# A change to a kernel

A Trainium2 kernel in raw Bass. Each change is traced through the code before it is run; then its result is given, and at the end why.

## The inputs

From the reference program:

~~~python
kernel_name = 'mk_gnn_resnorm_d2_gnn_r64_ab9b79'
~~~

The reference program's inputs, by name, type and shape:

~~~text
x: float32 [100000, 64]
src: int32 [50000]
dst: int32 [50000]
edge_attr_64: float32 [50000, 64]
edge_weight: float32 [50000]
edge_weight_n2: float32 [50000]
L0_gnn_W1: float32 [128, 128]
L0_gnn_b1: float32 [128]
L0_gnn_W2: float32 [128, 64]
L0_gnn_b2: float32 [64]
L1_gnn_Wq: float32 [4, 16, 16]
L1_gnn_Wk: float32 [4, 16, 16]
L1_gnn_Wv: float32 [4, 16, 16]
~~~

## The kernel

This version passes the check below.

~~~python
from contextlib import ExitStack
import concourse.bass as bass
from concourse import mybir
F32 = mybir.dt.float32
BF16 = mybir.dt.bfloat16
I32 = mybir.dt.int32
ALU = mybir.AluOpType
ACT = mybir.ActivationFunctionType
AX_X = mybir.AxisListType.X
P = 128
G = 4
C = 10
GROUPS = [(0, 4), (4, 4), (8, 2)]
EPS = 1e-5
def build(nc, x, src, dst, edge_attr, edge_w, edge_w2, W1, b1, W2, b2, Wq, Wk, Wv, out):
    N, F = x.shape
    E = edge_attr.shape[0]
    HID = W1.shape[1]
    HEADS, FH, _ = Wq.shape
    SB = E // P // G
    T = SB * G
    TF = E // P - T
    TL = T + TF
    TAIL = E - P * TL
    assert 0 < TF < G and 0 < TAIL < P
    CHUNKS = N // P // (2 * C) * 2
    COLS = CHUNKS * C
    REST = (N - P * COLS) // C
    assert REST * C == N - P * COLS and 0 < REST <= 32 and CHUNKS % 4 == 2
    SPARE = G * P
    CF = C * F
    agg_src = nc.dram_tensor("agg_src", (N + SPARE, F), F32).ap()
    agg_dst = nc.dram_tensor("agg_dst", (N + SPARE, F), F32).ap()
    agg = [agg_src, agg_dst]
    x1 = nc.dram_tensor("x1", (N, F), F32).ap()
    acc = nc.dram_tensor("acc", (N + SPARE, F), F32).ap()
    def main_nodes(a):
        return a[0:P * COLS, :].rearrange("(p j) f -> p (j f)", p=P)
    def rest_nodes(a):
        return a[P * COLS:N, :].rearrange("(p j) f -> p (j f)", p=REST)
    def is_rest(q):
        return isinstance(q, int) and q == CHUNKS
    def rows(q):
        return REST if is_rest(q) else P
    def chunk_of(a, q):
        return rest_nodes(a) if is_rest(q) else main_nodes(a)[:, bass.ds(q * CF, CF)]
    def is_tail(k):
        return isinstance(k, int) and k == SB
    def tiles(k):
        return TF + 1 if is_tail(k) else G
    def cols(table, k):
        return table[:, T:TL + 1] if is_tail(k) else table[:, bass.ds(k * G, G)]
    ZR = 16
    ZW = (N + SPARE) * F // P // ZR
    assert ZW * P * ZR == (N + SPARE) * F and ZW >= G * F
    with ExitStack() as ctx:
        def sb(name, shape, dt=F32):
            return ctx.enter_context(nc.sbuf_tensor(name, shape, dt))
        def sem(name):
            return ctx.enter_context(nc.semaphore(name))
        def slots_of(make, name, *args, slots=2):
            return [make(f"{name}{n}", *args) for n in range(slots)]
        def for_chains(make, name, *args, slots=2):
            return [slots_of(make, f"{name}{c}_", *args, slots=slots) for c in "sd"]
        zeros = sb("zeros", [P, ZW])
        ident = sb("ident", [P, P])
        earlier = sb("earlier", [P, G * P])
        w1 = sb("w1", [2 * F, HID])
        w2 = sb("w2", [HID, F])
        b1c = sb("b1c", [HID, 1])
        b2r = sb("b2r", [P, F])
        wqkv = sb("wqkv", [F, 3 * F])
        eps = sb("eps", [P, 1])
        idx_i = [sb("src_i", [P, TL + 1], I32), sb("dst_i", [P, TL + 1], I32)]
        idx_f = [sb("src_f", [P, TL + 1]), sb("dst_f", [P, TL + 1])]
        to_spare = [sb("src_spare", [P, TL + 1]), sb("dst_spare", [P, TL + 1])]
        spare_i = sb("spare_i", [P, G], I32)
        spare_f = sb("spare_f", [P, G])
        ew = sb("ew", [P, TL + 1])
        ew2 = sb("ew2", [P, TL + 1])
        weight = sb("weight", [P, TL + 1])
        attr = slots_of(sb, "attr", [P, G * F])
        col = for_chains(sb, "col", [P, G], slots=4)
        same = for_chains(sb, "same", [P, G * G * P], BF16)
        parts = slots_of(sb, "parts", [P, 3, G * F], BF16)
        left = slots_of(sb, "left", [P, G * F])
        rank = for_chains(sb, "rank", [P, G])
        move = for_chains(sb, "move", [P, G], slots=4)
        target = for_chains(sb, "target", [P, G], I32, slots=4)
        pay = for_chains(sb, "pay", [P, G * F], slots=4)
        gidx = slots_of(sb, "gidx", [P, G], I32, slots=4)
        xg = slots_of(sb, "xg", [P, G * F], slots=4)
        xgT = slots_of(sb, "xgT", [F, G * P])
        k_sb = slots_of(sb, "k_sb", [P, G * F])
        qk = slots_of(sb, "qk", [P, G * F])
        alpha = slots_of(sb, "alpha", [P, G * HEADS])
        alpha_w = slots_of(sb, "alpha_w", [P, G * HEADS])
        msg = slots_of(sb, "msg", [P, G * F])
        x_in = slots_of(sb, "x_in", [P, CF], slots=4)
        as_in = slots_of(sb, "as_in", [P, CF], slots=4)
        ad_in = slots_of(sb, "ad_in", [P, CF], slots=4)
        xa = slots_of(sb, "xa", [P, C * 2 * F])
        xb = slots_of(sb, "xb", [P, CF], slots=4)
        xaT = slots_of(sb, "xaT", [2 * F, 4 * P])
        hT = slots_of(sb, "hT", [HID, 4 * P])
        res = slots_of(sb, "res", [P, CF])
        dev = slots_of(sb, "dev", [P, CF], slots=4)
        sq = slots_of(sb, "sq", [P, CF])
        total = slots_of(sb, "total", [P, C])
        sqsum = slots_of(sb, "sqsum", [P, C])
        std = slots_of(sb, "std", [P, C])
        rstd = slots_of(sb, "rstd", [P, C])
        y_out = slots_of(sb, "y_out", [P, CF], slots=4)
        pairs = [ctx.enter_context(nc.psum_tensor(f"pair{b}", [P, 1024], F32)) for b in range(4)]
        banks = [pairs[b // 2][:, b % 2 * 512:b % 2 * 512 + 512] for b in range(8)]
        row_ps = [[banks[0], banks[1]], [banks[2], banks[3]]]
        sum_ps = [[banks[4], banks[5]], [banks[6], banks[7]]]
        QKV = 256
        qkv_ps = [pairs[1][:, 0:G * QKV].rearrange("p (g f) -> p g f", f=QKV),
                  pairs[3][:, 0:G * QKV].rearrange("p (g f) -> p g f", f=QKV)]
        xgT_ps = [pairs[1][0:F, 0:G * P], pairs[3][0:F, 0:G * P]]
        xaT_ps = banks[0:2]
        h_ps = banks[2:4]
        y_ps = [banks[4:6], banks[6:8]]
        HALF = C // 2
        S = {name: sem(name) for name in (
            "zero_made zeroed dense_consts idx_loaded filled ident_made mask_made spare_made table_step tables_made "
            "wqkv_zero wqkv_loaded eps_made "
            "a_x_copied a_prepped a_turned a_turn_sb a_h a_h_sb a_y a_res a_sum a_dev a_sq a_sqsum a_std a_rstd a_out "
            "attr_high attr_left attr_mid attr_split msg_high msg_left msg_mid msg_split "
            "m_gidx m_turned m_turn_sb m_qkv m_k_sb m_qk m_alpha m_alpha_w m_msg "
            "f_sum f_dev f_sq f_sqsum f_std f_rstd f_out").split()}
        attr_in = slots_of(sem, "attr_in")
        a_in = slots_of(sem, "a_in", slots=4)
        a_stored = slots_of(sem, "a_stored", slots=4)
        m_got = slots_of(sem, "m_got")
        f_in = slots_of(sem, "f_in", slots=4)
        f_stored = slots_of(sem, "f_stored", slots=4)
        chain = [{n: sem(f"{n}_{c}") for n in
                  ("col", "row", "same", "moved", "target", "sum", "pay", "scatter", "landed")}
                 for c in ("s1", "d1", "s2")]
        block = ctx.enter_context(nc.Block())
        def at(i, off):
            return 4 * i + off, off % 2, 2 * i + off // 2
        def exists(step, last):
            return not isinstance(step, int) or 0 <= step <= last
        def reuse(eng, semaphore, count):
            if not isinstance(count, int) or count > 0:
                eng.wait_ge(semaphore, count)
        def v3(tile, n, inner=F):
            return tile.rearrange("p (c f) -> p c f", f=inner)
        @block.sync
        def _(sp):
            for table, a in ((idx_i[0], src), (idx_i[1], dst), (ew, edge_w), (ew2, edge_w2)):
                for n, lo, hi in ((P, 0, T), (P, T, TL), (TAIL, TL, TL + 1)):
                    sp.dma_start(table[0:n, lo:hi], a[P * lo:P * lo + n * (hi - lo)].rearrange(
                        "(p t) -> p t", p=n)).then_inc(S["idx_loaded"], 16)
            sp.wait_ge(S["zero_made"], 1)
            for a in agg:
                sp.dma_start(a.rearrange("n f -> (n f)").rearrange("(p r w) -> p r w", p=P, r=ZR),
                             zeros[:, :].unsqueeze(1).to_broadcast([P, ZR, ZW])).then_inc(S["zeroed"], 16)
            sp.dma_start(acc[N:N + SPARE, :].rearrange("(p g) f -> p (g f)", p=P),
                         zeros[:, 0:G * F]).then_inc(S["zeroed"], 16)
            sp.dma_start(w1[:, :], W1).then_inc(S["dense_consts"], 16)
            sp.dma_start(w2[:, :], W2).then_inc(S["dense_consts"], 16)
            sp.dma_start(b1c[:, :], b1.rearrange("(h o) -> h o", o=1)).then_inc(S["dense_consts"], 16)
            sp.dma_start(b2r[:, :], b2.rearrange("(o f) -> o f", o=1).to_broadcast([P, F])).then_inc(S["dense_consts"], 16)
            sp.wait_ge(S["wqkv_zero"], 1)
            for n, w in enumerate((Wq, Wk, Wv)):
                for h in range(HEADS):
                    sp.dma_start(wqkv[h * FH:(h + 1) * FH, n * F + h * FH:n * F + (h + 1) * FH],
                                 w[h]).then_inc(S["wqkv_loaded"], 16)
            attr_main = edge_attr[0:P * T, :].rearrange("(p t) f -> p (t f)", p=P)
            def load_attr(i, off):
                k, s, _ = at(i, off)
                reuse(sp, S["attr_split"], k - 1)
                if is_tail(k):
                    sp.dma_start(attr[s][:, 0:TF * F], edge_attr[P * T:P * TL, :].rearrange(
                        "(p t) f -> p (t f)", p=P)).then_inc(attr_in[s], 16)
                    sp.dma_start(attr[s][0:TAIL, TF * F:(TF + 1) * F], edge_attr[P * TL:E, :]).then_inc(attr_in[s], 16)
                else:
                    sp.dma_start(attr[s][:, :], attr_main[:, bass.ds(k * G * F, G * F)]).then_inc(attr_in[s], 16)
            for n in range(4):
                load_attr(0, n)
            with sp.Fori(1, SB // 4) as i:
                for n in range(4):
                    load_attr(i, n)
            for k in range(SB // 4 * 4, SB + 1):
                load_attr(0, k)
            sp.wait_ge(chain[0]["scatter"], 16 * (TL + 1))
            sp.wait_ge(chain[1]["scatter"], 16 * (TL + 1))
            def load_nodes(i, off):
                q, s, _ = at(i, off)
                reuse(sp, S["a_x_copied"], q - 3)
                reuse(sp, S["a_prepped"], q - 3)
                for tile, a in ((x_in, x), (as_in, agg_src), (ad_in, agg_dst)):
                    sp.dma_start(tile[off % 4][0:rows(q), :], chunk_of(a, q)).then_inc(a_in[off % 4], 16)
            for n in range(8):
                load_nodes(0, n)
            with sp.Fori(2, CHUNKS // 4) as i:
                for n in range(4):
                    load_nodes(i, n)
            for q in range(CHUNKS // 4 * 4, CHUNKS + 1):
                load_nodes(0, q)
            sp.wait_ge(chain[2]["scatter"], 16 * (TL + 1))
            def load_acc(i, off):
                q, s, _ = at(i, off)
                reuse(sp, S["f_dev"], q - 3)
                sp.dma_start(x_in[off % 4][0:rows(q), :], chunk_of(acc, q)).then_inc(f_in[off % 4], 16)
            for n in range(8):
                load_acc(0, n)
            with sp.Fori(2, CHUNKS // 4) as i:
                for n in range(4):
                    load_acc(i, n)
            for q in range(CHUNKS // 4 * 4, CHUNKS + 1):
                load_acc(0, q)
            for s in range(4):
                sp.wait_ge(f_stored[s], 16 * ((CHUNKS - s) // 4 + 1))
        @block.gpsimd
        def _(pool):
            nc.gpsimd.memset(ident[:, :], 0.0).then_inc(S["filled"], 1)
            nc.gpsimd.memset(earlier[:, :], 1.0).then_inc(S["filled"], 1)
            pool.wait_ge(S["filled"], 2)
            nc.gpsimd.affine_select(out=ident[:, :], in_=ident[:, :], compare_op=ALU.not_equal, fill=1.0, base=0,
                                    pattern=[[-1, P]], channel_multiplier=1).then_inc(S["ident_made"], 1)
            own = earlier[:, (G - 1) * P:G * P]
            nc.gpsimd.affine_select(out=own, in_=own, compare_op=ALU.is_ge, fill=0.0, base=0,
                                    pattern=[[-1, P]], channel_multiplier=1).then_inc(S["mask_made"], 1)
            nc.gpsimd.iota(spare_i[:, :], pattern=[[P, G]], base=N, channel_multiplier=1).then_inc(S["spare_made"], 1)
            def scatter(ch, dest, c, i, off):
                k, s, _ = at(i, off)
                sm = chain[ch]
                pool.wait_ge(sm["pay"], k + 1)
                if not isinstance(k, int) or k > 0:
                    pool.wait_ge(sm["scatter"], 16 * G * k)
                    pool.sem_inc(sm["landed"], 1)
                for g in range(tiles(k)):
                    nc.gpsimd.indirect_dma_start(
                        dest[:, :], bass.IndirectOffsetOnAxis(ap=target[c][off % 4][:, g:g + 1], axis=0),
                        pay[c][off % 4][:, g * F:(g + 1) * F], None, compute_op=ALU.add).then_inc(sm["scatter"], 16)
            def sums_step(i, off):
                for c in (0, 1):
                    scatter(c, agg[c], c, i, off)
            pool.wait_ge(S["zeroed"], 48)
            for n in range(4):
                sums_step(0, n)
            with pool.Fori(1, SB // 4) as i:
                for n in range(4):
                    sums_step(i, n)
            for k in range(SB // 4 * 4, SB + 1):
                sums_step(0, k)
            def prep(i, off):
                q, s, m = at(i, off)
                n = rows(q)
                pool.wait_ge(a_in[off % 4], 48 * (i + off // 4 + 1))
                reuse(pool, S["a_turned"], 3 * (q - 1))
                nc.gpsimd.tensor_tensor(xa[s][0:n, :].rearrange("p (c f) -> p c f", c=C)[:, :, F:2 * F],
                                        v3(as_in[off % 4][0:n, :], n), v3(ad_in[off % 4][0:n, :], n), ALU.add)
                reuse(pool, S["a_res"], q - 3)
                nc.gpsimd.tensor_tensor(v3(xb[off % 4][0:n, :], n), v3(x_in[off % 4][0:n, :], n),
                                        b2r[0:n, :].unsqueeze(1).to_broadcast([n, C, F]),
                                        ALU.add).then_inc(S["a_prepped"], 1)
            def scale(pre, stored, per_store, i, off):
                q, s, m = at(i, off)
                n = rows(q)
                pool.wait_ge(S[pre + "rstd"], q + 1)
                reuse(pool, stored[off % 4], per_store * (i + off // 4))
                nc.gpsimd.tensor_tensor(v3(y_out[off % 4][0:n, :], n), v3(dev[off % 4][0:n, :], n),
                                        rstd[s][0:n, :].unsqueeze(2).to_broadcast([n, C, F]),
                                        ALU.mult).then_inc(S[pre + "out"], 1)
            def dense_step(i, off):
                if exists(at(i, off)[0], CHUNKS):
                    prep(i, off)
                if exists(at(i, off - 3)[0], CHUNKS):
                    scale("a_", a_stored, 32, i, off - 3)
            pool.wait_ge(S["dense_consts"], 64)
            for n in range(8):
                dense_step(0, n)
            with pool.Fori(2, CHUNKS // 4) as i:
                for n in range(4):
                    dense_step(i, n)
            for q in range(CHUNKS // 4 * 4, CHUNKS + 4):
                dense_step(0, q)
            def gather(i, off):
                k, s, m = at(i, off)
                for g in range(tiles(k)):
                    n = TAIL if is_tail(k) and g == TF else P
                    nc.gpsimd.indirect_dma_start(
                        xg[off % 4][0:n, g * F:(g + 1) * F], None, x1[:, :],
                        bass.IndirectOffsetOnAxis(ap=gidx[off % 4][0:n, g:g + 1], axis=0)).then_inc(m_got[s], 16)
            def attend_step(i, off):
                k = at(i, off)[0]
                if exists(k, SB):
                    pool.wait_ge(S["m_gidx"], k + 1)
                if exists(at(i, off - 3)[0], SB):
                    scatter(2, acc, 0, i, off - 3)
                if exists(k, SB):
                    gather(i, off)
            for s in range(4):
                pool.wait_ge(a_stored[s], 32 * ((CHUNKS - s) // 4 + 1))
            for n in range(4):
                attend_step(0, n)
            with pool.Fori(1, SB // 4) as i:
                for n in range(4):
                    attend_step(i, n)
            for k in range(SB // 4 * 4, SB + 4):
                attend_step(0, k)
            def last_step(i, off):
                if exists(at(i, off - 2)[0], CHUNKS):
                    scale("f_", f_stored, 16, i, off - 2)
            for n in range(2, 8):
                last_step(0, n)
            with pool.Fori(2, CHUNKS // 4) as i:
                for n in range(4):
                    last_step(i, n)
            for q in range(CHUNKS // 4 * 4, CHUNKS + 3):
                last_step(0, q)
        @block.scalar
        def _(act):
            def stage_col(ch, c, i, off):
                k, s, _ = at(i, off)
                reuse(act, chain[ch]["target"], k - 3)
                nc.scalar.copy(col[c][off % 4][:, 0:tiles(k)], cols(idx_f[c], k)).then_inc(chain[ch]["col"], 1)
            def copy_pay(ch, c, i, off):
                k, s, _ = at(i, off)
                act.wait_ge(chain[ch]["sum"], k + 1)
                act.wait_ge(chain[ch]["target"], k + 1)
                reuse(act, chain[ch]["landed"], k - 3)
                w = tiles(k) * F
                nc.scalar.copy(pay[c][off % 4][:, 0:w], sum_ps[c][s][:, 0:w]).then_inc(chain[ch]["pay"], 1)
            def sums_step(i, off):
                for c in (0, 1):
                    if exists(at(i, off)[0], SB):
                        stage_col(c, c, i, off)
                for c in (0, 1):
                    if exists(at(i, off - 1)[0], SB):
                        copy_pay(c, c, i, off - 1)
            act.wait_ge(S["tables_made"], 1)
            for n in range(4):
                sums_step(0, n)
            with act.Fori(1, SB // 4) as i:
                for n in range(4):
                    sums_step(i, n)
            for k in range(SB // 4 * 4, SB + 2):
                sums_step(0, k)
            def copy_turned(i, n3):
                q, g, u = 4 * i + n3 // 3, n3 % 3, n3 % 2
                w = GROUPS[g][1] * rows(q)
                act.wait_ge(S["a_turned"], 3 * q + g + 1)
                reuse(act, S["a_h"], 3 * q + g - 1)
                nc.scalar.copy(xaT[u][:, 0:w], xaT_ps[u][:, 0:w]).then_inc(S["a_turn_sb"], 1)
            def relu(i, n3):
                q, g, u = 4 * i + n3 // 3, n3 % 3, n3 % 2
                if not exists(q, CHUNKS):
                    return
                w = GROUPS[g][1] * rows(q)
                act.wait_ge(S["a_h"], 3 * q + g + 1)
                reuse(act, S["a_y"], 3 * q + g - 1)
                nc.scalar.activation(hT[u][:, 0:w], h_ps[u][:, 0:w], ACT.Relu,
                                     bias=b1c[:, 0:1]).then_inc(S["a_h_sb"], 1)
            def square(pre, i, off):
                q, s, _ = at(i, off)
                if not exists(q, CHUNKS):
                    return
                n = rows(q)
                act.wait_ge(S[pre + "dev"], q + 1)
                reuse(act, S[pre + "sqsum"], q - 1)
                nc.scalar.activation(sq[s][0:n, :], dev[off % 4][0:n, :], ACT.Square).then_inc(S[pre + "sq"], 1)
            def root(pre, i, off):
                q, s, _ = at(i, off)
                if not exists(q, CHUNKS):
                    return
                n = rows(q)
                act.wait_ge(S[pre + "sqsum"], q + 1)
                reuse(act, S[pre + "rstd"], q - 1)
                nc.scalar.activation(std[s][0:n, :], sqsum[s][0:n, :], ACT.Sqrt, scale=1.0 / F,
                                     bias=eps[0:n, 0:1]).then_inc(S[pre + "std"], 1)
            def store(pre, dests, stored, i, off):
                q, s, _ = at(i, off)
                if not exists(q, CHUNKS):
                    return
                act.wait_ge(S[pre + "out"], q + 1)
                for dest in dests:
                    act.dma_start(chunk_of(dest, q), y_out[off % 4][0:rows(q), :]).then_inc(stored[off % 4], 16)
            def dense_step(i, off):
                here = exists(at(i, off)[0], CHUNKS)
                for g in range(3):
                    if here:
                        copy_turned(i, 3 * off + g)
                    relu(i, 3 * off + g - 1)
                    if g == 0:
                        square("a_", i, off - 2)
                root("a_", i, off - 2)
                store("a_", (x1, acc), a_stored, i, off - 3)
            act.wait_ge(S["dense_consts"], 64)
            act.wait_ge(S["eps_made"], 1)
            for n in range(8):
                dense_step(0, n)
            with act.Fori(2, CHUNKS // 4) as i:
                for n in range(4):
                    dense_step(i, n)
            for q in range(CHUNKS // 4 * 4, CHUNKS + 4):
                dense_step(0, q)
            def stage_gather(i, off):
                k, s, m = at(i, off)
                reuse(act, m_got[s], 16 * G * m)
                reuse(act, S["m_turned"], k - 3)
                nc.scalar.copy(gidx[off % 4][:, 0:tiles(k)], cols(idx_f[1], k)).then_inc(S["m_gidx"], 1)
            def copy_edges(i, off):
                k, s, _ = at(i, off)
                w = tiles(k)
                act.wait_ge(S["m_turned"], k + 1)
                reuse(act, S["m_qkv"], k - 1)
                nc.scalar.copy(xgT[s][:, 0:w * P], xgT_ps[s][:, 0:w * P]).then_inc(S["m_turn_sb"], 1)
                act.wait_ge(S["m_qkv"], k + 1)
                reuse(act, S["m_qk"], k - 1)
                nc.scalar.copy(v3(k_sb[s][:, 0:w * F], P), qkv_ps[s][:, 0:w, F:2 * F]).then_inc(S["m_k_sb"], 1)
            def attend_step(i, off):
                if exists(at(i, off)[0], SB):
                    stage_col(2, 0, i, off)
                if exists(at(i, off + 2)[0], SB):
                    stage_gather(i, off + 2)
                if exists(at(i, off)[0], SB):
                    copy_edges(i, off)
                if exists(at(i, off - 1)[0], SB):
                    copy_pay(2, 0, i, off - 1)
            stage_gather(0, 0)
            stage_gather(0, 1)
            for n in range(4):
                attend_step(0, n)
            with act.Fori(1, SB // 4 - 1) as i:
                for n in range(4):
                    attend_step(i, n)
            for k in range(SB // 4 * 4 - 4, SB + 2):
                attend_step(0, k)
            def last_step(i, off):
                root("f_", i, off - 1)
                square("f_", i, off)
                store("f_", (out,), f_stored, i, off - 2)
            for n in range(8):
                last_step(0, n)
            with act.Fori(2, CHUNKS // 4) as i:
                for n in range(4):
                    last_step(i, n)
            for q in range(CHUNKS // 4 * 4, CHUNKS + 3):
                last_step(0, q)
        @block.tensor
        def _(pe):
            def turn_cols(ch, c, i, off):
                k, s, _ = at(i, off)
                pe.wait_ge(chain[ch]["col"], k + 1)
                reuse(pe, chain[ch]["same"], k - 1)
                for g in range(tiles(k)):
                    last = nc.tensor.transpose(row_ps[c][s][:, g * P:(g + 1) * P],
                                               col[c][off % 4][:, g:g + 1].to_broadcast([P, P]), ident[:, :])
                last.then_inc(chain[ch]["row"], 1)
            def sum_same(ch, c, i, off):
                k, s, _ = at(i, off)
                pe.wait_ge(chain[ch]["same"], k + 1)
                reuse(pe, chain[ch]["pay"], k - 1)
                for a in range(tiles(k)):
                    for b in range(a, tiles(k)):
                        at_b = b * G * P + a * P
                        for part in range(3):
                            last = nc.tensor.matmul(sum_ps[c][s][:, a * F:(a + 1) * F],
                                                    same[c][s][:, at_b:at_b + P],
                                                    parts[s][:, part, b * F:(b + 1) * F],
                                                    start=(b == a and part == 0),
                                                    stop=(b == tiles(k) - 1 and part == 2))
                last.then_inc(chain[ch]["sum"], 1)
            def sums_step(i, off):
                for c in (0, 1):
                    if exists(at(i, off)[0], SB):
                        turn_cols(c, c, i, off)
                if exists(at(i, off - 1)[0], SB):
                    pe.wait_ge(S["attr_split"], at(i, off - 1)[0] + 1)
                    for c in (0, 1):
                        sum_same(c, c, i, off - 1)
            pe.wait_ge(S["ident_made"], 1)
            for n in range(4):
                sums_step(0, n)
            with pe.Fori(1, SB // 4) as i:
                for n in range(4):
                    sums_step(i, n)
            for k in range(SB // 4 * 4, SB + 2):
                sums_step(0, k)
            def turn_nodes(i, n3):
                q, g, u = 4 * i + n3 // 3, n3 % 3, n3 % 2
                if not exists(q, CHUNKS):
                    return
                s, n = (n3 // 3) % 2, rows(q)
                if g == 0:
                    pe.wait_ge(S["a_x_copied"], q + 1)
                    pe.wait_ge(S["a_prepped"], q + 1)
                reuse(pe, S["a_turn_sb"], 3 * q + g - 1)
                c0, nc_ = GROUPS[g]
                for c in range(nc_):
                    last = nc.tensor.transpose(xaT_ps[u][:, c * n:(c + 1) * n],
                                               xa[s][0:n, (c0 + c) * 2 * F:(c0 + c + 1) * 2 * F], ident[0:n, 0:n])
                last.then_inc(S["a_turned"], 1)
            def hidden(i, n3):
                q, g, u = 4 * i + n3 // 3, n3 % 3, n3 % 2
                if not exists(q, CHUNKS):
                    return
                w = GROUPS[g][1] * rows(q)
                pe.wait_ge(S["a_turn_sb"], 3 * q + g + 1)
                reuse(pe, S["a_h_sb"], 3 * q + g - 1)
                nc.tensor.matmul(h_ps[u][:, 0:w], w1[:, :], xaT[u][:, 0:w], start=True,
                                 stop=True).then_inc(S["a_h"], 1)
            def project(i, n3):
                q, g, u = 4 * i + n3 // 3, n3 % 3, n3 % 2
                if not exists(q, CHUNKS):
                    return
                s, n = (n3 // 3) % 2, rows(q)
                pe.wait_ge(S["a_h_sb"], 3 * q + g + 1)
                if g == 0:
                    reuse(pe, S["a_res"], q - 1)
                c0, nc_ = GROUPS[g]
                for c in range(nc_):
                    half, at_c = (c0 + c) // HALF, (c0 + c) % HALF * F
                    last = nc.tensor.matmul(y_ps[s][half][0:n, at_c:at_c + F], hT[u][:, c * n:(c + 1) * n],
                                            w2[:, :], start=True, stop=True)
                last.then_inc(S["a_y"], 1)
            def dense_step(i, off):
                for g in range(3):
                    turn_nodes(i, 3 * off + g)
                    hidden(i, 3 * off + g - 1)
                    project(i, 3 * off + g - 2)
            pe.wait_ge(S["dense_consts"], 64)
            for n in range(8):
                dense_step(0, n)
            with pe.Fori(2, CHUNKS // 4) as i:
                for n in range(4):
                    dense_step(i, n)
            for q in range(CHUNKS // 4 * 4, CHUNKS + 2):
                dense_step(0, q)
            def turn_edges(i, off):
                k, s, m = at(i, off)
                for g in range(tiles(k)):
                    last = nc.tensor.transpose(xgT_ps[s][:, g * P:(g + 1) * P], xg[off % 4][:, g * F:(g + 1) * F],
                                               ident[:, :])
                last.then_inc(S["m_turned"], 1)
            def project_edges(i, off):
                k, s, m = at(i, off)
                pe.wait_ge(S["m_turn_sb"], k + 1)
                for g in range(tiles(k)):
                    last = nc.tensor.matmul(qkv_ps[s][:, g, 0:3 * F], xgT[s][:, g * P:(g + 1) * P], wqkv[:, :],
                                            start=True, stop=True)
                last.then_inc(S["m_qkv"], 1)
            def attend_step(i, off):
                k, s, m = at(i, off)
                if exists(k, SB):
                    pe.wait_ge(m_got[s], 16 * G * m + 16 * tiles(k))
                    reuse(pe, S["m_msg"], k - 1)
                    turn_cols(2, 0, i, off)
                    turn_edges(i, off)
                if exists(at(i, off - 1)[0], SB):
                    pe.wait_ge(S["msg_split"], at(i, off - 1)[0] + 1)
                    sum_same(2, 0, i, off - 1)
                if exists(k, SB):
                    project_edges(i, off)
            pe.wait_ge(S["wqkv_loaded"], 16 * 3 * HEADS)
            for n in range(4):
                attend_step(0, n)
            with pe.Fori(1, SB // 4) as i:
                for n in range(4):
                    attend_step(i, n)
            for k in range(SB // 4 * 4, SB + 2):
                attend_step(0, k)
        @block.vector
        def _(dve):
            nc.vector.memset(zeros[:, :], 0.0).then_inc(S["zero_made"], 1)
            nc.vector.memset(wqkv[:, :], 0.0).then_inc(S["wqkv_zero"], 1)
            nc.vector.memset(eps[:, :], EPS).then_inc(S["eps_made"], 1)
            nc.vector.memset(weight[:, TL:TL + 1], 0.0)
            dve.wait_ge(S["spare_made"], 1)
            nc.vector.tensor_copy(spare_f[:, :], spare_i[:, :]).then_inc(S["table_step"], 1)
            dve.wait_ge(S["table_step"], 1)
            dve.wait_ge(S["idx_loaded"], 16 * 12)
            for c in (0, 1):
                nc.vector.tensor_copy(idx_f[c][:, 0:TL], idx_i[c][:, 0:TL])
                nc.vector.tensor_copy(idx_f[c][:, TL:TL + 1], spare_f[:, TF:TF + 1]).then_inc(S["table_step"], 1)
            dve.wait_ge(S["table_step"], 3)
            for c in (0, 1):
                nc.vector.tensor_copy(idx_f[c][0:TAIL, TL:TL + 1],
                                      idx_i[c][0:TAIL, TL:TL + 1]).then_inc(S["table_step"], 1)
            for n, lo, hi in ((P, 0, TL), (TAIL, TL, TL + 1)):
                nc.vector.scalar_tensor_tensor(out=weight[0:n, lo:hi], in0=ew[0:n, lo:hi], scalar=float(FH) ** -0.5,
                                               in1=ew2[0:n, lo:hi], op0=ALU.mult, op1=ALU.mult)
            dve.wait_ge(S["table_step"], 5)
            for c in (0, 1):
                nc.vector.tensor_tensor(to_spare[c][:, 0:T].rearrange("p (k g) -> p k g", g=G),
                                        spare_f[:, :].unsqueeze(1).to_broadcast([P, SB, G]),
                                        idx_f[c][:, 0:T].rearrange("p (k g) -> p k g", g=G), ALU.subtract)
                last = nc.vector.tensor_tensor(to_spare[c][:, T:TL + 1], spare_f[:, 0:TF + 1],
                                               idx_f[c][:, T:TL + 1], ALU.subtract)
            last.then_inc(S["tables_made"], 1)
            dve.wait_ge(S["tables_made"], 1)
            dve.wait_ge(S["mask_made"], 1)
            def compare(ch, c, i, off):
                k, s, _ = at(i, off)
                sm, t = chain[ch], tiles(k)
                dve.wait_ge(sm["row"], k + 1)
                reuse(dve, sm["sum"], k - 1)
                for b in range(t):
                    w = (b + 1) * P
                    last = nc.vector.scalar_tensor_tensor(
                        out=same[c][s][:, b * G * P:b * G * P + w], in0=row_ps[c][s][:, 0:w],
                        scalar=col[c][off % 4][:, b:b + 1], in1=earlier[:, G * P - w:G * P],
                        op0=ALU.is_equal, op1=ALU.mult, accum_out=rank[c][s][:, b:b + 1])
                last.then_inc(sm["same"], 1)
                dve.wait_ge(sm["same"], k + 1)
                nc.vector.scalar_tensor_tensor(out=move[c][off % 4][:, 0:t], in0=rank[c][s][:, 0:t], scalar=1.5,
                                               in1=cols(to_spare[c], k), op0=ALU.is_gt,
                                               op1=ALU.mult).then_inc(sm["moved"], 1)
                dve.wait_ge(sm["moved"], k + 1)
                reuse(dve, sm["landed"], k - 3)
                nc.vector.tensor_tensor(target[c][off % 4][:, 0:t], move[c][off % 4][:, 0:t], col[c][off % 4][:, 0:t],
                                        ALU.add).then_inc(sm["target"], 1)
            def split(name, value, i, off):
                k, s, _ = at(i, off)
                w = tiles(k) * F
                high, mid, low = (parts[s][:, part, 0:w] for part in range(3))
                nc.vector.tensor_copy(high, value[s][:, 0:w]).then_inc(S[name + "_high"], 1)
                dve.wait_ge(S[name + "_high"], k + 1)
                nc.vector.tensor_tensor(left[s][:, 0:w], value[s][:, 0:w], high, ALU.subtract).then_inc(S[name + "_left"], 1)
                dve.wait_ge(S[name + "_left"], k + 1)
                nc.vector.tensor_copy(mid, left[s][:, 0:w]).then_inc(S[name + "_mid"], 1)
                dve.wait_ge(S[name + "_mid"], k + 1)
                nc.vector.tensor_tensor(low, left[s][:, 0:w], mid, ALU.subtract).then_inc(S[name + "_split"], 1)
            def sums_step(i, off):
                k, s, m = at(i, off)
                dve.wait_ge(attr_in[s], 16 * (m + 1) + 16 * is_tail(k))
                for c in (0, 1):
                    reuse(dve, chain[c]["sum"], k - 1)
                split("attr", attr, i, off)
                for c in (0, 1):
                    compare(c, c, i, off)
            for n in range(4):
                sums_step(0, n)
            with dve.Fori(1, SB // 4) as i:
                for n in range(4):
                    sums_step(i, n)
            for k in range(SB // 4 * 4, SB + 1):
                sums_step(0, k)
            def deviate(pre, value, i, off):
                q, s, _ = at(i, off)
                n = rows(q)
                nc.vector.tensor_reduce(total[s][0:n, :], v3(value[0:n, :], n), AX_X,
                                        ALU.add).then_inc(S[pre + "sum"], 1)
                dve.wait_ge(S[pre + "sum"], q + 1)
                reuse(dve, S[pre + "out"], q - 3)
                nc.vector.scalar_tensor_tensor(out=v3(dev[off % 4][0:n, :], n),
                                               in0=total[s][0:n, :].unsqueeze(2).to_broadcast([n, C, F]),
                                               scalar=-1.0 / F, in1=v3(value[0:n, :], n), op0=ALU.mult,
                                               op1=ALU.add).then_inc(S[pre + "dev"], 1)
            def sum_squares(pre, i, off):
                q, s, _ = at(i, off)
                if not exists(q, CHUNKS):
                    return
                n = rows(q)
                dve.wait_ge(S[pre + "sq"], q + 1)
                nc.vector.tensor_reduce(sqsum[s][0:n, :], v3(sq[s][0:n, :], n), AX_X,
                                        ALU.add).then_inc(S[pre + "sqsum"], 1)
            def invert(pre, i, off):
                q, s, _ = at(i, off)
                if not exists(q, CHUNKS):
                    return
                n = rows(q)
                dve.wait_ge(S[pre + "std"], q + 1)
                nc.vector.reciprocal(rstd[s][0:n, :], std[s][0:n, :]).then_inc(S[pre + "rstd"], 1)
            def copy_x(i, off):
                q, s, m = at(i, off)
                n = rows(q)
                dve.wait_ge(a_in[off % 4], 48 * (i + off // 4 + 1))
                reuse(dve, S["a_turned"], 3 * (q - 1))
                nc.vector.tensor_copy(xa[s][0:n, :].rearrange("p (c f) -> p c f", c=C)[:, :, 0:F],
                               v3(x_in[off % 4][0:n, :], n)).then_inc(S["a_x_copied"], 1)
            def dense_step(i, off):
                if exists(at(i, off + 2)[0], CHUNKS):
                    copy_x(i, off + 2)
                sum_squares("a_", i, off - 1)
                q, s, _ = at(i, off)
                if exists(q, CHUNKS):
                    n = rows(q)
                    dve.wait_ge(S["a_prepped"], q + 1)
                    dve.wait_ge(S["a_y"], 3 * q + 3)
                    for half in (0, 1):
                        lo = half * HALF * F
                        last = nc.vector.tensor_tensor(res[s][0:n, lo:lo + HALF * F], y_ps[s][half][0:n, 0:HALF * F],
                                                       xb[off % 4][0:n, lo:lo + HALF * F], ALU.add)
                    last.then_inc(S["a_res"], 1)
                    dve.wait_ge(S["a_res"], q + 1)
                    deviate("a_", res[s], i, off)
                invert("a_", i, off - 1)
            copy_x(0, 0)
            copy_x(0, 1)
            for n in range(8):
                dense_step(0, n)
            with dve.Fori(2, CHUNKS // 4) as i:
                for n in range(4):
                    dense_step(i, n)
            for q in range(CHUNKS // 4 * 4, CHUNKS + 2):
                dense_step(0, q)
            def message(i, off):
                k, s, _ = at(i, off)
                t = tiles(k)
                dve.wait_ge(S["m_k_sb"], k + 1)
                nc.vector.tensor_tensor(v3(qk[s][:, 0:t * F], P),
                                        qkv_ps[s][:, 0:t, 0:F],
                                        v3(k_sb[s][:, 0:t * F], P), ALU.mult).then_inc(S["m_qk"], 1)
                dve.wait_ge(S["m_qk"], k + 1)
                nc.vector.tensor_reduce(alpha[s][:, 0:t * HEADS],
                                        qk[s][:, 0:t * F].rearrange("p (h f) -> p h f", f=FH), AX_X,
                                        ALU.add).then_inc(S["m_alpha"], 1)
                dve.wait_ge(S["m_alpha"], k + 1)
                nc.vector.tensor_tensor(alpha_w[s][:, 0:t * HEADS].rearrange("p (g h) -> p g h", h=HEADS),
                                        alpha[s][:, 0:t * HEADS].rearrange("p (g h) -> p g h", h=HEADS),
                                        cols(weight, k).unsqueeze(2).to_broadcast([P, t, HEADS]),
                                        ALU.mult).then_inc(S["m_alpha_w"], 1)
                dve.wait_ge(S["m_alpha_w"], k + 1)
                nc.vector.tensor_tensor(msg[s][:, 0:t * F].rearrange("p (g h f) -> p g h f", g=t, f=FH),
                                        qkv_ps[s][:, 0:t, 2 * F:3 * F].rearrange("p g (h f) -> p g h f", f=FH),
                                        alpha_w[s][:, 0:t * HEADS].rearrange("p (g h) -> p g h", h=HEADS)
                                        .unsqueeze(3).to_broadcast([P, t, HEADS, FH]),
                                        ALU.mult).then_inc(S["m_msg"], 1)
            def attend_step(i, off):
                compare(2, 0, i, off)
                message(i, off)
                dve.wait_ge(S["m_msg"], at(i, off)[0] + 1)
                split("msg", msg, i, off)
            for n in range(4):
                attend_step(0, n)
            with dve.Fori(1, SB // 4) as i:
                for n in range(4):
                    attend_step(i, n)
            for k in range(SB // 4 * 4, SB + 1):
                attend_step(0, k)
            def last_step(i, off):
                q, s, m = at(i, off)
                sum_squares("f_", i, off - 1)
                if exists(q, CHUNKS):
                    dve.wait_ge(f_in[off % 4], 16 * (i + off // 4 + 1))
                    deviate("f_", x_in[off % 4], i, off)
                invert("f_", i, off - 1)
            for n in range(8):
                last_step(0, n)
            with dve.Fori(2, CHUNKS // 4) as i:
                for n in range(4):
                    last_step(i, n)
            for q in range(CHUNKS // 4 * 4, CHUNKS + 3):
                last_step(0, q)
_INS = ["x", "src", "dst", "edge_attr_64", "edge_weight", "edge_weight_n2", "L0_gnn_W1", "L0_gnn_b1", "L0_gnn_W2",
        "L0_gnn_b2", "L1_gnn_Wq", "L1_gnn_Wk", "L1_gnn_Wv"]
def kernel(**inputs):
    import numpy as _np
    import concourse.bacc as _bacc
    from concourse import mybir as _mybir
    from concourse.bass_utils import run_bass_kernel_spmd as _run
    nc = _bacc.Bacc("TRN2", target_bir_lowering=False, num_devices=1)
    arrays, args = {}, []
    for name in _INS:
        a = _np.ascontiguousarray(inputs[name])
        arrays[f"in_{name}"] = a
        args.append(nc.dram_tensor(f"in_{name}", a.shape, _mybir.dt.from_np(a.dtype), kind="ExternalInput").ap())
    out = nc.dram_tensor("out_0", inputs["x"].shape, _mybir.dt.float32, kind="ExternalOutput").ap()
    build(nc, *args, out)
    r = _run(nc, [arrays], core_ids=[0])
    return r.results[0]["out_0"]
~~~

## The check

Each version is built for the chip and then run in the instruction-level simulator with its race detector on. The run must end, and the outputs must be finite and agree with the reference within bounds. A version can fail by a data race, a semaphore race, a deadlock, NaN or inf, wrong values, a read of memory that it has not written, or a refusal by the build. The simulator fills memory that was never written with NaN and refuses most reads of bytes that still belong to an earlier tile. The race detector takes semaphore waits and drains, with what follows from them, as order. Queue order serves between TensorE's matmuls and transposes, except in the row-tile case below; on another engine it does not order a compute instruction's write after an earlier compute instruction's read, whatever the distance. It also counts as data races, when nothing orders them, two engines on one PSUM bank and 32-partition quadrant, reads included; two matmuls from different row tiles of one tiling mode into one bank and quadrant; and two Pool instructions in which different Q7 cores both read or both write the same 16 partitions, the cores being counted from each operand's start partition. A wait on an engine's compute instruction covers its earlier compute instructions. Most reads of SBUF or PSUM bytes last written under another tensor's name are refused, padding included.

## Change 1, to the kernel above

~~~diff
--- before.py
+++ after.py
@@ -434,15 +434,15 @@
             for k in range(SB // 4 * 4 - 4, SB + 2):
                 attend_step(0, k)
             def last_step(i, off):
+                square("f_", i, off)
                 root("f_", i, off - 1)
-                square("f_", i, off)
-                store("f_", (out,), f_stored, i, off - 2)
+                store("f_", (out,), f_stored, i, off - 3)
             for n in range(8):
                 last_step(0, n)
             with act.Fori(2, CHUNKS // 4) as i:
                 for n in range(4):
                     last_step(i, n)
-            for q in range(CHUNKS // 4 * 4, CHUNKS + 3):
+            for q in range(CHUNKS // 4 * 4, CHUNKS + 4):
                 last_step(0, q)
         @block.tensor
         def _(pe):
@@ -738,11 +738,11 @@
                 attend_step(0, k)
             def last_step(i, off):
                 q, s, m = at(i, off)
-                sum_squares("f_", i, off - 1)
                 if exists(q, CHUNKS):
                     dve.wait_ge(f_in[off % 4], 16 * (i + off // 4 + 1))
                     deviate("f_", x_in[off % 4], i, off)
-                invert("f_", i, off - 1)
+                sum_squares("f_", i, off - 1)
+                invert("f_", i, off - 2)
             for n in range(8):
                 last_step(0, n)
             with dve.Fori(2, CHUNKS // 4) as i:
~~~

### Trace

1. The hunks, in order.
 - Scalar `last_step`: `square("f_", i, off)` now precedes `root("f_", i, off - 1)`. This touches `sq`, `std` and semaphores `f_sq`, `f_std`.
 - Scalar: `store` goes from `off - 2` to `off - 3`, which moves a wait on `f_out` and the read of `y_out`.
 - Scalar: the last loop runs to `CHUNKS + 4`.
 - Vector `last_step`: `sum_squares(off - 1)` moves after `deviate(off)`, and `invert` goes from `off - 1` to `off - 2`. This touches `sqsum`, `rstd`, `f_sqsum`, `f_rstd`.

2. Trip counts. Store of chunk CHUNKS happens at scalar step CHUNKS+3, inside `CHUNKS + 4`. Vector runs through step CHUNKS+2, where `invert` reaches CHUNKS. Pool still does `scale(off - 2)` through step CHUNKS+2. Every chunk is handled once, and negative indices in the prologue are skipped by `exists`.

3. Can the new order deadlock? At step q, `square(q)` needs `f_dev` q+1 and `f_sqsum` q-1; the latter is sum_squares(q-2) of vector step q-1. `root(q-1)` needs `f_sqsum` q (vector step q) and `f_rstd` q-2, from invert(q-3) in vector step q-1. `deviate(q)` needs `f_out` q-3, hence scale(q-4), whose rstd came at vector step q-2. Pool's scale(q-2) needs the store of chunk q-6, issued at scalar step q-3. Every dependency points to earlier work; no cycle.

4. Slots `sq`, `std`, `sqsum`. `reuse(act, S[pre + "sqsum"], q - 1)` covers sq, and `reuse(act, S[pre + "rstd"], q - 1)` covers std. For sqsum, sum_squares(q-1) overwrites what root(q-3) read; vector step q-1 ran invert(q-3), which waited on `f_std` q-2. All three are ordered.

5. Slots `total` and `dev`. deviate(q) overwrites total of q-2; the wait `f_sum` q in step q-1 covers the earlier vector reader. dev[q%4] was read by square(q-4) and scale(q-4); `reuse(dve, S[pre + "out"], q - 3)` covers the scale, which itself depends on the squares. Ordered.

6. Slot `rstd`, two deep: is the write by invert ordered after Pool's read? At step q, invert(q-2) overwrites the value that scale(q-4) read, so `f_out` q-3 is needed. `deviate(q)`, earlier in that same step, waits for exactly q-3. Early steps and the Fori body are therefore closed: at q=6, invert(4) needs scale(0..2) done partly through `f_out` 3, that is scales 0, 1, 2, and scale(2) is the reader of slot 0.

7. The tail lacks that wait. At vector step CHUNKS+1, `if exists(q, CHUNKS)` skips deviate. Take CHUNKS=10: step 11 runs sum_squares(10), then invert(9), which writes `rstd[1]`. Scale(7) reads `rstd[1]`, so `f_out` 8 is required. The last vector wait on `f_out` was in deviate(10), for 7, covering scales 0 to 6 only.

8. Does a scalar path supply it? invert(9) waits on `f_std` 10, from root(9) in scalar step 10. Before that root, the latest store on the scalar queue is store(6) in step 9, waiting on `f_out` 7. store(7), which waits for 8, now comes after root(9) in step 10. sum_squares(10) waits on `f_sq` 11, from square(10), also ahead of store(7). With the old `off - 2`, step 9 would have held store(7), giving 8 before root(9); the shift removed that cover.

9. Other paths: root(9) waits on `f_sqsum` 10 and `f_rstd` 8, both vector counts. The load of chunk 10 waits on `f_dev` 7. Neither carries scale(7). So Pool's read in scale(7) and Vector's write in invert(9) have no order between them. They share partitions 0 to 127 of `rstd[1]`.

10. The next tail step repeats it. invert(10) writes `rstd[0]` on REST partitions, and scale(8) read it; `f_out` 9 is needed. root(10), in scalar step 11, follows only store(7), which gives 8. This is open too.

11. Is the pair saved by distance in time? The engines run independent instruction streams synchronised only through semaphores, as the Trainium skill's architecture page states, so being two chunks apart is not an order. The values would probably be right on a typical schedule, yet the detector judges order by waits.

12. Forecast: the run proceeds without deadlock to the last phase, and the detector reports a write-after-read race on `rstd` between Pool's `scale` and Vector's `invert` in the last two vector steps. No earlier fault was found.

Verdict before the run: it fails with a data race (chance of passing: 7 in 100).

### Result

The version failed with a data race.

~~~text
RaceCondition: Single-core race (core 0)
WRITE(rstd1) without proper synchronization with prior op READ(rstd1) which is Pool instruction #1887, but this WRITE is only synchronized with Pool instructions through #1886.
Prior Instruction I-1152 :  PL TensorTensor wait:S[f_stored3]>=288 out=[dt.float32@y_out3_set:[[640, 128], [1, 640]]] in=[dt.float32@dev3_set:[[640, 128], [1, 640]], dt.float32@rstd1_set:[[10, 128], [1, 10], [0, 64]]] op=AluOpType.mult  update:S[f_out]++1
Current Instruction I-5285 : DVE Reciprocal wait:S[f_std]>=78 out=[dt.float32@rstd1_set:[[10, 128], [1, 10]]] in=[dt.float32@std1_set:[[10, 128], [1, 10]]]  update:S[f_rstd]++1
~~~

## Trying a fix

Steps 7 and 8 of the trace found this. The `Reciprocal` waiting for `f_std` 78 is invert(77); the Pool read waiting for `f_stored3` 288 is scale(75), both on `rstd1`. Step 10's pair needs the same cure: a Vector wait for `f_out` q - 3 before `invert`, also where `deviate` is skipped.

~~~diff
--- before.py
+++ after.py
@@ -743,4 +743,5 @@
                     deviate("f_", x_in[off % 4], i, off)
                 sum_squares("f_", i, off - 1)
+                reuse(dve, S["f_out"], q - 3)
                 invert("f_", i, off - 2)
             for n in range(8):
~~~

In step q the new wait covers scale(q-4), the last reader of the slot that invert(q-2) overwrites. In the two last steps it asks for one scale more each, 76 and 77 if CHUNKS is 78. Scale(q-4) needs only invert(q-4) and the store of chunk q-8, both earlier, so no cycle forms. While `deviate` runs the wait merely repeats its count. The remaining slots recount as ordered, leaving a small risk of a hidden fault. Chance of passing: 95 in 100.

The patched version passed the check.

The run confirms that the one added wait closes both tail pairs and that no deadlock or second fault shows; the patched version was not run on a chip. The patch cures the fault. It gives up only the freedom of the last two `invert` calls to run ahead of Pool's `scale`, and keeps every line of the change. The same wait placed only where `deviate` is skipped would also serve.

## Why change 1 failed

The deciding rule is that engines are ordered only by semaphores, as the Trainium skill's architecture page states. Before the change, a Scalar store that stood ahead of `root` carried the missing count through the drain steps, where no `deviate` waits.

A chip would be exposed too: Pool's `scale` can be held by its store wait while Vector overwrites the slot. That harm is not run.

The trace in hindsight. Step 7 decided it, and step 8 found the lost cover. Step 7's example with CHUNKS=10 stands in for the real count, and its pair is the one reported. The failing run stopped before step 10's second pair, the final chunk's invert against scale(CHUNKS-2), which is real by the same count. The patched version closes it, since its wait also stands in the last Vector step. Step 11's remark that the values would probably be right was not tested.

To carry over. When a software-pipelined stage is moved by a step, list which waits of neighbouring stages order each slot's reuse, and recheck the drain steps, where guards such as `exists` skip the stage that carried the wait.
